# A change to a kernel

A Trainium2 kernel in raw Bass. Each change is traced through the code before it is run; then its result is given, and at the end why.

## The inputs

From the reference program:

~~~python
kernel_name = 'mk_flamingo_gated_d2_seqx_r4_2cb2d4'
~~~

The reference program's inputs, by name, type and shape:

~~~text
x: float32 [4, 512, 512]
ctx_512: float32 [4, 512, 128]
g_xattn: float32 [2]
g_ffn: float32 [2]
L0_xattn_W_k: float32 [128, 128]
L0_xattn_b_k: float32 [128]
L0_xattn_ln_gamma: float32 [512]
L0_xattn_ln_beta: float32 [512]
L0_ffn_w1: float32 [2048, 512]
L0_ffn_b1: float32 [2048]
L0_ffn_ln_g: float32 [2048]
L0_ffn_ln_b: float32 [2048]
L0_ffn_w2: float32 [512, 2048]
L0_ffn_b2: float32 [512]
L1_xattn_q_norm_w: float32 [512]
L1_xattn_k_norm_w: float32 [128]
L1_xattn_w_out: float32 [512, 512]
L1_ffn_gate_w: float32 [2816, 512]
L1_ffn_down_w: float32 [512, 1408]
L1_ffn_gate_norm_w: float32 [512]
L1_ffn_down_norm_w: float32 [1408]
~~~

## The kernel

This version passes the check below. Parts that the changes do not touch are left out, as marked.

~~~python
import concourse.bass as bass
from concourse import mybir
from contextlib import ExitStack
P = 128
BATCH, SEQ, DIM = 4, 512, 512
TILES = SEQ // P
CH = DIM // P
CTX = 128
INNER = 2048
IC = INNER // P
INTER = 1408
NC1 = INTER // P
HEADS, KV_HEADS = 16, 4
GROUP = HEADS // KV_HEADS
HD = DIM // HEADS
MAGIC = 1.5 * 2.0 ** 23
# ... lines 17 to 22 left out
AX = mybir.AxisListType.X
class Tally:
    def __init__(self, sem):
        self.sem, self.base, self.k, self.per, self.turn = sem, 0, 0, 0, None
    def enter(self, turn, per):
        self.base, self.k, self.per, self.turn = self.base + self.k, 0, per, turn
    def leave(self, turns):
        assert self.k == self.per, (self.sem, self.k, self.per)
        self.base, self.k, self.turn = self.base + turns * self.per, 0, None
# ... lines 32 to 34 left out
    def mark(self, instruction):
        instruction.then_inc(self.sem, 1)
        self.k += 1
        return self.value()
def held(engine, sem, value, passed):
    engine.wait_ge(sem, value)
    engine.sem_inc(passed, 1)
def ds(start, size):
    return bass.ds(start, size)
def flamingo(nc, a, out, upto=4):
    ctx = ExitStack()
    with ctx:
        def sb(name, shape, dt=fp32, where=ctx):
            return where.enter_context(nc.sbuf_tensor(name, shape, dt))
        def ps(name, shape, dt=fp32, where=ctx):
            return where.enter_context(nc.psum_tensor(name, shape, dt))
        def sem(name, where=ctx):
            return where.enter_context(nc.semaphore(name))
        xs = sb("xs", [P, BATCH * TILES, DIM])
# ... lines 54 to 87 left out
        else:
            stored = sem("stored_early")
            with nc.Block() as block:
                @block.sync
                def _(sp):
                    sp.dma_start(out_view, xs[:]).then_inc(stored, 16)
                    sp.wait_ge(stored, 16)
        w1.close()
def xattn0(nc, a, ph, sb, ps, sem, g):
    EPS_IN, EPS_SIM = 1e-5, 1e-6
    xs, ident, ident_b, ident_h, ones = g["xs"], g["ident"], g["ident_b"], g["ident_h"], g["ones"]
# ... lines 99 to 102 left out
    def t(name, shape, dt=fp32):
        return sb("a_" + name, shape, dt, ph)
    def s(name):
        return sem("a_" + name, ph)
# ... lines 107 to 113 left out
    xn = t("xn", [P, TILES, DIM])
# ... lines 115 to 120 left out
    mv = t("mv", [P, TILES, 2])
# ... lines 122 to 140 left out
    step = s("dve_step")
# ... lines 142 to 151 left out
    with nc.Block() as block:
        @block.sync
        def _(sp):
            sp.dma_start(xs[:, 0:TILES, :], g["x_view"][:, 0:TILES, :]).then_inc(x0_loaded, 16)
# ... lines 156 to 160 left out
            sp.dma_start(gamma[:], a["gamma"].rearrange("(o n) -> o n", o=1).broadcast_to([P, SEQ])).then_inc(vec_loaded, 16)
            sp.dma_start(beta[:], a["beta"].rearrange("(o n) -> o n", o=1).broadcast_to([P, SEQ])).then_inc(vec_loaded, 16)
            sp.dma_start(xs[:, TILES:, :], g["x_view"][:, TILES:, :]).then_inc(x_loaded, 16)
# ... lines 164 to 166 left out
        def _(dve):
            small = Tally(step)
            def head(b, first):
# ... lines 170 to 175 left out
                nc.vector.tensor_scalar(ve[:], mv[:, :, 1], EPS_IN, None, ALU.add).then_inc(ve_ready, 1)
# ... lines 177 to 183 left out
            def tail(b):
# ... lines 185 to 191 left out
                nc.vector.tensor_scalar(ve2[:], mv2[:, :, 1], EPS_SIM, None, ALU.add).then_inc(ve2_ready, 1)
# ... lines 193 to 230 left out
            last = small.mark(nc.vector.tensor_reduce(wtot[:], wabs[:].rearrange("p (w c) -> p w c", w=2),
                                                      axis=AX, op=ALU.add))
# ... lines 233 to 238 left out
            nc.vector.reciprocal(winv[:], w0_scale[:]).then_inc(w_scale_ready, 1)
# ... lines 240 to 254 left out
        def _(pool):
            pool.wait_ge(consts_ready, 1)
            def inv_sqrt(dst, src, ready, value, done):
                pool.wait_ge(ready, value)
                nc.gpsimd.tensor_tensor(dst[:], src[:], minus_half[:], ALU.pow).then_inc(done, 1)
# ... lines 260 to 280 left out
        def _(act):
            def evacuate(b, first):
# ... lines 283 to 285 left out
                nc.scalar.activation(kvT[:], kv_ps[:], ACT.Identity, bias=bk[:, 0:1]).then_inc(kvT_ready, 1)
# ... lines 287 to 289 left out
                nc.scalar.activation(kv[:].rearrange("p t d -> p (t d)"), kv_ps[:], ACT.Copy).then_inc(kv_ready, 1)
                for c in range(CH):
                    act.wait_ge(xT_done, b * CH + c + 1)
                    nc.scalar.activation(xT[:, c, :], xT_ps[c % 2][:], ACT.Copy).then_inc(xT_ready, 1)
                act.wait_ge(o_done, b + 1)
                nc.scalar.activation(oT[:], o_ps[:], ACT.Copy, scale=float(SEQ) ** -0.5).then_inc(oT_ready, 1)
# ... lines 296 to 317 left out
        def _(pe):
            def project(b, first):
                if not first:
                    pe.wait_ge(kv_ready, b)
                nc.tensor.matmul(kv_ps[:], wkT[:], ctxT[:, ds(b * SEQ, SEQ)], start=True, stop=True).then_inc(kvT_done, 1)
# ... lines 323 to 355 left out
            nc.tensor.matmul(kv_ps[:, 0:2], ones[:], wtot[:], start=True, stop=True).then_inc(wtot_done, 1)
def ffn0(nc, a, ph, sb, ps, sem, g):
    EPS = 1e-5
# ... lines 359 to 364 stand in the diff
        return sem("b_" + name, ph)
    b1 = t("b1", [P, INNER])
    ln_g = t("ln_g", [P, INNER])
    ln_b = t("ln_b", [P, INNER])
    b2g = t("b2g", [P, DIM])
    scale2 = t("scale2", [P, 1])
# ... lines 371 to 377 stand in the diff
    h = t("h", [P, TILES, INNER])
    h2 = t("h2", [P, 2, INNER])
    junk1, junk2 = t("junk1", [P, INNER], bf16), t("junk2", [P, INNER], bf16)
# ... lines 381 to 384 left out
    d2, e2, qs2, dq2 = t("d2", [P, TILES]), t("e2", [P, TILES]), t("qs2", [P, TILES]), t("dq2", [P, TILES])
# ... lines 386 to 388 left out
    t1_ps = ps("b_t1", [P, 2 * DIM], bf16, ph)
    t2_ps = [ps(f"b_t2{k}", [P, HALF], bf16, ph) for k in range(2)]
    y_ps = ps("b_y", [P, DIM], where=ph)
    vec_loaded = s("vec_loaded")
    setup, step, pstep = s("setup"), s("dve_step"), s("pool_step")
    ve_ready, c1_ready = s("ve_ready"), s("c1_ready")
    xq_ready, xqt_done, xqT_ready = s("xq_ready"), s("xqt_done"), s("xqT_ready")
    up_done, z_ready = s("up_done"), s("z_ready")
    silu_done, gelu_done, nmu_ready, css_ready, rstd_ready = (
        s("silu_done"), s("gelu_done"), s("nmu_ready"), s("css_ready"), s("rstd_ready"))
# ... lines 399 to 405 stand in the diff
        def _(sp):
            for dst, name, n in ((b1, "b1", INNER), (ln_g, "ln_g", INNER), (ln_b, "ln_b", INNER), (b2g, "b2", DIM)):
                sp.dma_start(dst[:], a[name].rearrange("(o n) -> o n", o=1).broadcast_to([P, n])).then_inc(vec_loaded, 16)
        @block.vector
        def _(dve):
            small = Tally(step)
            def statistics(b):
                for i in range(TILES):
                    last = small.mark(nc.vector.bn_stats(bn[:, i, :], xs[:, ds(b * TILES + i, 1), :]))
                held(dve, step, last, passed)
                for i in range(TILES):
# ... lines 417 to 430 stand in the diff
                                                          ALU.max, ALU.mult))
                dve.wait_ge(step, last)
# ... lines 433 to 453 stand in the diff
                                               op0=ALU.add, op1=ALU.mult).then_inc(u_ready, 1)
                dve.wait_ge(u_ready, n + 1)
# ... lines 456 to 523 stand in the diff
                held(pool, ssq_ready, n + 1, pool_passed)
                then(nc.gpsimd.tensor_scalar(ra[:, c], ssq[:, c], 1.0 / INNER, EPS, ALU.mult, ALU.add))
                then(nc.gpsimd.tensor_tensor(r2[:, c], ra[:, c], minus_half[:, 0:1], ALU.pow))
                held(pool, mx2_ready, n + 1, pool_passed)
# ... lines 528 to 628 stand in the diff
                at = (i % 2) * DIM
# ... lines 630 to 635 stand in the diff
                        pe.wait_ge(z_ready, 2 * n + k - 1)
                    for m in range(2):
                        for c in range(CH):
                            at = k * HALF + m * DIM
# ... lines 640 to 647 stand in the diff
                        pe.wait_ge(q2T_ready, 2 * n + k - 1)
                    for c in range(IC // 2):
# ... lines 650 to 679 stand in the diff
        g["xs"], g["ident"], g["ident_b"], g["ident_h"], g["gate4"], g["minus_half"])
    AUG = 3 * HD + 1
    KEPT = 1280
    PT_AT = [0, 512, 896, 1152]
    NEXT = BATCH - 1
    def t(name, shape, dt=fp32):
        return sb("c_" + name, shape, dt, ph)
    def s(name):
        return sem("c_" + name, ph)
# ... lines 689 to 697 left out
    bn, mv, vq, cq = t("bn", [P, TILES, 6]), t("mv", [P, TILES, 2]), t("vq", [P, TILES]), t("cq", [P, TILES])
    ksq, kss, vk, ck = t("ksq", [P, TILES, CTX]), t("kss", [P, TILES]), t("vk", [P, TILES]), t("ck", [P, TILES])
    xa, rot, rot2 = t("xa", [P, 2, DIM]), t("rot", [P, 2, DIM]), t("rot2", [P, DIM])
    kaug = t("kaug", [P, TILES, KV_HEADS, AUG + 1], fp16)
    krep = t("krep", [P, TILES, KV_HEADS, GROUP, HD], fp16)
    qhi = t("qhi", [P, TILES, DIM], fp16)
    qaug = t("qaug", [P, TILES, HEADS, AUG + 1], fp16)
    kband = t("kband", [P, KV_HEADS, GROUP, SEQ], fp16)
    kT = t("kT", [P, KV_HEADS, SEQ], fp16)
    qT = t("qT", [P, KV_HEADS, SEQ], fp16)
# ... lines 708 to 714 stand in the diff
    s_ps = [ps(f"c_s{k}", [P, SEQ], where=ph) for k in range(2)]
    av_ps, den_ps = ps("c_av", [P, SEQ], where=ph), ps("c_den", [P, SEQ], where=ph)
    const_loaded, wo_loaded = s("const_loaded"), s("wo_loaded")
    kctx_loaded, vctx_loaded = s("kctx_loaded"), s("vctx_loaded")
    setup, psetup = s("setup"), s("pool_setup")
    step, pstep = s("dve_step"), s("pool_step")
# ... lines 721 to 724 left out
        s("xa_ready"), s("q_ready"), s("qhi_ready"), s("qlo_ready"), s("qhi2_ready"))
    tr_done, tr_read = s("tr_done"), s("tr_read")
    mx_done, mx_read = s("mx_done"), s("mx_read")
# ... lines 728 to 733 stand in the diff
        return b * TR_ALL + unit + 1
    passed, pool_passed = sem("xattn1_passed", ph), sem("xattn1_pool_passed", ph)
    with nc.Block() as block:
        @block.sync
        def _(sp):
            sp.dma_start(cos[:], a["cos"].rearrange("(t p) j -> p t j", p=P)).then_inc(const_loaded, 16)
            sp.dma_start(ssin[:], a["ssin"].rearrange("(t p) j -> p t j", p=P)).then_inc(const_loaded, 16)
            sp.dma_start(qw[:], a["q_w"].rearrange("(o n) -> o n", o=1).broadcast_to([P, DIM])).then_inc(const_loaded, 16)
# ... lines 742 to 748 left out
            with sp.Fori(0, NEXT) as b:
                sp.wait_ge(ka_ready, b + 1)
                sp.dma_start(kctx[:], view[:, ds(b + 1, 1)]).then_inc(kctx_loaded, 16)
                sp.wait_ge(av_done, (b + 1) * KV_HEADS + 2)
                sp.dma_start(vctx[:], view[:, ds(b + 1, 1)]).then_inc(vctx_loaded, 16)
# ... lines 754 to 756 left out
        def _(pool):
# ... lines 758 to 781 left out
            def prepare(b, first):
# ... lines 783 to 794 left out
                nc.gpsimd.tensor_tensor(ksq[:].rearrange("p t c -> p (t c)"), rot2[:], rot[:, 0, :], ALU.add).then_inc(k_ready, 1)
# ... lines 796 to 810 left out
        def _(dve):
            dve.sem_inc(attn_ready, 1)
            small = Tally(step)
            def statistics(b):
# ... lines 815 to 822 left out
                nc.vector.tensor_scalar(vk[:], kss[:], 1.0 / CTX, EPS, ALU.mult, ALU.add).then_inc(vk_ready, 1)
# ... lines 824 to 829 left out
                nc.vector.tensor_scalar(vq[:], mv[:, :, 1], 1.0 + EPS, EPS * EPS, ALU.mult, ALU.add).then_inc(vq_ready, 1)
# ... lines 831 to 873 left out
            def maxima(b, base, units):
                for j in units:
                    grp, i, n = j // 16, j % 16 // 4, j % 4
                    dve.wait_ge(mx_done, base + j + 1)
                    nc.vector.tensor_reduce(mx[:, grp, i, n:n + 1], mx_ps[j % 2][:, 0:(i + 1) * P], axis=AX,
                                            op=ALU.max).then_inc(mx_read, 1)
                    if j % 16 == 15:
                        dve.wait_ge(mx_read, base + j + 1)
                        nc.vector.tensor_scalar(qaug[:, :, grp * GROUP:(grp + 1) * GROUP, AUG - 1], mx[:, grp, :, :],
                                                -1.0, None, ALU.mult).then_inc(shift_ready, 1)
# ... lines 884 to 892 stand in the diff
                    dve.wait_ge(mx_done, base + i + 1)
                    nc.vector.scalar_tensor_tensor(out=x, in0=mx_ps[i % 2][:], scalar=gate4[:, 1:2], in1=x,
                                                   op0=ALU.mult, op1=ALU.add).then_inc(mx_read, 1)
            def attend(b, more):
                base = b * (MX_ALL + TILES) + MX_ALL
                if more:
                    prepare(b + 1)
                divide(b, 0)
                if more:
# ... lines 902 to 928 left out
        def _(act):
            act.sem_inc(exp_done, 2)
            unit = Tally(tr_read)
            def copy_out(dst, half):
                act.wait_ge(tr_done, unit.value() + 1)
                return unit.mark(nc.scalar.activation(dst, half, ACT.Copy))
            def half():
                return tr_ps[unit.k % 2]
            def exponentials(b, grp):
                for n in range(GROUP):
                    for k in range(3):
                        u = (b * KV_HEADS + grp) * 3 * GROUP + n * 3 + k
                        act.wait_ge(s_done, u + 1)
                        if n == 0 and k == 0:
                            act.wait_ge(av_done, b * KV_HEADS + grp + 1)
# ... lines 944 to 949 stand in the diff
                    act.wait_ge(tr_done, b * TR_ALL)
                nc.scalar.activation(kaug[:].rearrange("p t h j -> p (t h) j")[:, :, HD:2 * HD],
                                     ksq[:].rearrange("p t (h j) -> p (t h) j", j=HD), ACT.Copy).then_inc(khi2_ready, 1)
                for grp in range(KV_HEADS):
                    act.wait_ge(tr_done, unit.value() + 1)
                    src = half()
                    for n in range(GROUP):
                        rows = slice(n * HD, (n + 1) * HD)
                        last = nc.scalar.activation(kband[rows, grp, n, :], src[rows, :], ACT.Copy)
# ... lines 959 to 968 left out
            def heads(groups):
                for grp in groups:
                    for n in range(GROUP):
                        h = grp * GROUP + n
                        act.wait_ge(tr_done, unit.value() + 1)
                        unit.mark(nc.scalar.activation(qaT[0:AUG, h, :], half()[0:AUG, :], ACT.Copy))
            def keys():
                for grp in range(KV_HEADS):
                    act.wait_ge(tr_done, unit.value() + 1)
                    unit.mark(nc.scalar.activation(kT[0:AUG, grp, :], half()[0:AUG, :], ACT.Copy))
            def attend(b, more):
                exponentials(b, 0)
                if more:
                    keys_for_maxima(b + 1)
# ... lines 983 to 992 stand in the diff
            keys_for_maxima(0)
            queries_for_maxima(0)
# ... lines 995 to 997 left out
            with act.Fori(0, NEXT) as b:
                unit.enter(b, TR_ALL)
# ... lines 1000 to 1003 left out
        def _(pe):
            pe.sem_inc(av_done, 2)
# ... lines 1006 to 1021 left out
            def heads(b, groups):
# ... lines 1023 to 1025 left out
                for grp in groups:
                    pe.wait_ge(shift_ready, b * KV_HEADS + grp + 1)
# ... lines 1028 to 1033 left out
            def maxima(b, base, units):
                for j in units:
                    grp, i, n = j // 16, j % 16 // 4, j % 4
# ... lines 1037 to 1056 left out
            def weigh(b, grp, kt):
                if kt == 0:
                    if grp == 0:
                        pe.wait_ge(vctx_loaded, 16 * b + 16)
                    pe.wait_ge(exp_done, (b * KV_HEADS + grp + 1) * 3 * GROUP + 2)
                    pe.wait_ge(attn_ready, b * KV_HEADS + grp + 1)
# ... lines 1063 to 1068 left out
                if kt == TILES - 1:
                    last.then_inc(av_done, 1)
            def project(b, base):
                for i in range(TILES):
                    pe.wait_ge(mx_read, base + i - 1)
                    if i == 0:
                        pe.wait_ge(attn_ready, (b + 1) * KV_HEADS + 1)
# ... lines 1076 to 1079 left out
            def attend(b, more):
                base = b * (MX_ALL + TILES) + MX_ALL
                done = 0
# ... lines 1083 to 1127 left out
def weights1(nc, a, ph, sb, ps, sem, g):
# ... lines 1129 to 1139 left out
    step, pstep = sem("w_step", ph), sem("w_pstep", ph)
# ... lines 1141 to 1144 left out
    with nc.Block() as block:
# ... lines 1146 to 1176 left out
        def _(dve):
            dve.wait_ge(wabs_ready, CHUNKS)
            nc.vector.tensor_reduce(wtot[:, 0:1], wabs[:, 0:CH], axis=AX, op=ALU.add).then_inc(wtot_ready, 1)
            nc.vector.tensor_reduce(wtot[:, 1:2], wabs[:, CH:], axis=AX, op=ALU.add).then_inc(wtot_ready, 1)
            dve.wait_ge(wtot_done, 1)
            nc.vector.tensor_scalar(w1_scale[:, 0:1], tot_ps[:, 0:1], 1.0 / (WIDE * DIM), 1e-5, ALU.mult, ALU.max).then_inc(scale_ready, 1)
            nc.vector.tensor_scalar(w1_scale[:, 1:2], tot_ps[:, 1:2], 1.0 / (INTER * DIM), 1e-5, ALU.mult, ALU.max).then_inc(scale_ready, 1)
            dve.wait_ge(scale_ready, 2)
            nc.vector.reciprocal(winv[:], w1_scale[:]).then_inc(inv_ready, 1)
# ... lines 1186 to 1195 left out
def ffn1(nc, a, ph, sb, ps, sem, g):
    EPS = 1e-5
    xs, ident_b, gate4, minus_half, out_view = g["xs"], g["ident_b"], g["gate4"], g["minus_half"], g["out_view"]
# ... lines 1199 to 1201 left out
    TOTAL = BATCH * TILES
    TURN = 6 * P
    def t(name, shape, dt=fp32):
        return sb("d_" + name, shape, dt, ph)
    def s(name):
        return sem("d_" + name, ph)
    gw, dw = t("gw", [P, DIM]), t("dw", [P, INTER])
    scale2, minus_one = t("scale2", [P, 1]), t("minus_one", [P, 1])
    bn, mv = t("bn", [P, TILES, 6]), t("mv", [P, TILES, 2])
    ve, c1 = t("ve", [P, TILES]), t("c1", [P, TILES])
    xn, xq = t("xn", [P, 2, DIM]), t("xq", [P, 2, DIM], bf16)
    mx1, d1, qs1, dq1 = t("mx1", [P, TILES]), t("d1", [P, TILES]), t("qs1", [P, TILES]), t("dq1", [P, TILES])
# ... lines 1214 to 1218 left out
    mx2, m2, d2, qs2, dq2 = (t("mx2", [P, TILES]), t("m2", [P, TILES]), t("d2", [P, TILES]),
# ... lines 1220 to 1225 left out
    y_ps = ps("d_y", [P, DIM], where=ph)
    vec_loaded, setup, step, pstep = s("vec_loaded"), s("setup"), s("dve_step"), s("pool_step")
    ve_ready, c1_ready = s("ve_ready"), s("c1_ready")
    xq_ready, xqt_done, xqT_ready = s("xq_ready"), s("xqt_done"), s("xqT_ready")
    gu_done, sg_ready, gu_read, h_ready = s("gu_done"), s("sg_ready"), s("gu_read"), s("h_ready")
    ssq_ready, r2_ready, h3_ready, mx2_ready, qs2_ready = (
        s("ssq_ready"), s("r2_ready"), s("h3_ready"), s("mx2_ready"), s("qs2_ready"))
    rounded, q2_ready = s("rounded"), s("q2_ready")
    q2t_done, q2T_ready = s("q2t_done"), s("q2T_ready")
    y_done, x_ready, stored = s("y_done"), s("x_ready"), s("stored")
    def past(n, first):
        return not isinstance(n, int) or n >= first
    def valid(n):
        return not isinstance(n, int) or 0 <= n < TOTAL
    passed, pool_passed = s("passed"), s("pool_passed")
    with nc.Block() as block:
        @block.sync
        def _(sp):
            sp.dma_start(gw[:], a["gate_w"].rearrange("(o n) -> o n", o=1).broadcast_to([P, DIM])).then_inc(vec_loaded, 16)
            sp.dma_start(dw[:], a["down_w"].rearrange("(o n) -> o n", o=1).broadcast_to([P, INTER])).then_inc(vec_loaded, 16)
            with sp.Fori(0, TOTAL) as n:
                sp.wait_ge(x_ready, n + 1)
                sp.dma_start(out_view[:, ds(n, 1), :], xs[:, ds(n, 1), :]).then_inc(stored, 16)
            sp.wait_ge(stored, 16 * TOTAL)
        @block.vector
        def _(dve):
            small = Tally(step)
            def statistics(b):
                for i in range(TILES):
                    last = small.mark(nc.vector.bn_stats(bn[:, i, :], xs[:, ds(b * TILES + i, 1), :]))
                held(dve, step, last, passed)
                for i in range(TILES):
                    last = small.mark(nc.vector.bn_aggr(mv[:, i, :], bn[:, i, :]))
                dve.wait_ge(step, last)
                nc.vector.tensor_scalar(ve[:], mv[:, :, 1], 1.0 + EPS, EPS * EPS, ALU.mult, ALU.add).then_inc(ve_ready, 1)
            def quantise(n, i, batch):
                if not valid(n):
                    return
                if i == 0:
                    dve.wait_ge(c1_ready, batch + 1)
# ... lines 1266 to 1282 left out
                nc.vector.tensor_scalar(xq[:, i % 2, :], xn[:, i % 2, :], -MAGIC, None, ALU.add).then_inc(xq_ready, 1)
# ... lines 1284 to 1300 left out
            def largest(n, i):
                if not valid(n):
                    return
                dve.wait_ge(h3_ready, n + 1)
                nc.vector.tensor_reduce(mx2[:, i:i + 1], h3[:, i % 2, :], axis=AX, op=ALU.max,
                                        apply_absolute_value=True).then_inc(mx2_ready, 1)
            def integers(n, i):
                if not valid(n):
                    return
                dve.wait_ge(rounded, n + 1)
                if past(n, 2):
                    dve.wait_ge(q2t_done, 2 * (n - 1))
                nc.vector.tensor_scalar(q2[:, i % 2, :], h3[:, i % 2, :], -MAGIC, None, ALU.add).then_inc(q2_ready, 1)
            def residual(n, i):
                if not valid(n):
                    return
                x = xs[:, ds(n, 1), :]
                dve.wait_ge(y_done, n + 1)
                nc.vector.scalar_tensor_tensor(out=x, in0=y_ps[:], scalar=dq2[:, i:i + 1], in1=x,
                                               op0=ALU.mult, op1=ALU.add).then_inc(x_ready, 1)
            def batch(b):
# ... lines 1322 to 1349 left out
        def _(pool):
# ... lines 1351 to 1357 left out
            def scales(n, c):
                held(pool, mx2_ready, n + 1, pool_passed)
                then(nc.gpsimd.tensor_scalar(m2[:, c], mx2[:, c], 1e-5, 1.0 / QMAX, ALU.max, ALU.mult))
                if past(n, TILES):
                    pool.wait_ge(x_ready, n - TILES + 1)
                small.mark(nc.gpsimd.tensor_tensor(dq2[:, c], m2[:, c], scale2[:], ALU.mult))
                nc.gpsimd.tensor_tensor(qs2[:, c], m2[:, c], minus_one[:], ALU.pow).then_inc(qs2_ready, 1)
            def inputs_scale(b):
                pool.wait_ge(ve_ready, b + 1)
                nc.gpsimd.tensor_tensor(c1[:], ve[:], minus_half[:], ALU.pow).then_inc(c1_ready, 1)
            def batch(b):
                for i in range(TILES):
                    n = b * TILES + i
                    if i == TILES - 1 and not (isinstance(b, int) and b >= BATCH - 1):
                        inputs_scale(b + 1)
                    if valid(n - 1):
                        k = (i - 1) % TILES
                        inverse_rms(n - 1, slice(k, k + 1))
                        scales(n - 1, slice(k, k + 1))
# ... lines 1377 to 1386 left out
        def _(act):
            def gather(n, i):
                if not valid(n):
                    return
                act.wait_ge(xqt_done, n + 1)
                if past(n, 2):
                    act.wait_ge(gu_done, PARTS * (n - 1))
                nc.scalar.activation(xqT[:, i % 2, :, :].rearrange("p c n -> p (c n)"), t1_ps[:], ACT.Copy).then_inc(xqT_ready, 1)
            def silu(n, i, k):
                if not valid(n):
                    return
                part = n * PARTS + k
                act.wait_ge(gu_done, part + 1)
                if past(part, 2):
                    act.wait_ge(h_ready, part - 1)
                nc.scalar.activation(sg[:, k % 2, :], gu_ps[k % 2][:, 0, 0:PART], ACT.Silu,
                                     scale=dq1[:, i:i + 1]).then_inc(sg_ready, 1)
            def squares(n, i):
                if not valid(n):
                    return
                act.wait_ge(h_ready, PARTS * (n + 1))
                if past(n, 1):
                    act.wait_ge(ssq_ready, n)
                nc.scalar.activation(junk[:], h[:, i % 2, :], ACT.Square, accum_out=ssq[:, i:i + 1]).then_inc(ssq_ready, 1)
            def rounding(n, i):
                if not valid(n):
                    return
                act.wait_ge(qs2_ready, n + 1)
                nc.scalar.activation(h3[:, i % 2, :], h3[:, i % 2, :], ACT.Copy, scale=qs2[:, i:i + 1],
                                     bias=MAGIC).then_inc(rounded, 1)
            def gather2(n):
                if not valid(n):
                    return
                for k, (lo, hi) in enumerate(((0, 6), (6, NC1))):
                    act.wait_ge(q2t_done, 2 * n + k + 1)
                    if k == 0 and past(n, 1):
                        act.wait_ge(y_done, n)
                    nc.scalar.activation(q2T[:, lo:hi, :].rearrange("p c n -> p (c n)"), t2_ps[k][:, 0:(hi - lo) * P],
                                         ACT.Copy).then_inc(q2T_ready, 1)
            def batch(b):
                for i in range(TILES):
                    n = b * TILES + i
                    squares(n - 1, (i - 1) % TILES)
                    silu(n, i, 0)
                    gather(n + 1, i + 1)
                    silu(n, i, 1)
                    rounding(n - 2, (i - 2) % TILES)
                    silu(n, i, 2)
                    gather2(n - 3)
                    silu(n, i, 3)
# ... lines 1437 to 1443 left out
        def _(pe):
            def turn_inputs(n, i):
                if not valid(n):
                    return
                pe.wait_ge(xq_ready, n + 1)
                if past(n, 1):
                    pe.wait_ge(xqT_ready, n)
                for c in range(CH):
                    last = nc.tensor.transpose(t1_ps[:, c * P:(c + 1) * P], xq[:, i % 2, c * P:(c + 1) * P], ident_b[:])
                last.then_inc(xqt_done, 1)
            def up(n, i, parts):
# ... lines 1455 to 1468 left out
            def turn_hidden(n, i):
# ... lines 1470 to 1479 left out
            def down(n):
                if not valid(n):
                    return
                if past(n, 1):
                    pe.wait_ge(x_ready, n)
                pe.wait_ge(q2T_ready, 2 * n + 2)
                for c in range(NC1):
                    last = nc.tensor.matmul(y_ps[:], q2T[:, c, :], downq[:, c, :], start=(c == 0), stop=(c == NC1 - 1))
                last.then_inc(y_done, 1)
            def batch(b):
                for i in range(TILES):
                    n = b * TILES + i
                    up(n, i, (0,))
                    turn_inputs(n + 1, i + 1)
                    up(n, i, (1,))
                    turn_hidden(n - 3, (i - 3) % TILES)
                    up(n, i, (2, 3))
                    down(n - 3)
# ... lines 1498 to 1541 left out
~~~

## The check

Each version is built for the chip and then run in the instruction-level simulator with its race detector on. The run must end, and the outputs must be finite and agree with the reference within bounds. A version can fail by a data race, a semaphore race, a deadlock, NaN or inf, wrong values, a read of memory that it has not written, or a refusal by the build. The simulator fills memory that was never written with NaN and refuses most reads of bytes that still belong to an earlier tile.

## Change 1, to the kernel above

~~~diff
--- before.py
+++ after.py
@@ -359,6 +359,7 @@
     xs, ident_b, gate4, minus_half = g["xs"], g["ident_b"], g["gate4"], g["minus_half"]
     w1q, w2q, w0_scale = g["w1q"], g["w2q"], g["w0_scale"]
     HALF = INNER // 2
+    TOTAL = BATCH * TILES
     def t(name, shape, dt=fp32):
         return sb("b_" + name, shape, dt, ph)
     def s(name):
@@ -371,7 +372,7 @@
     minus_one = t("minus_one", [P, 1])
     bn, mv = t("bn", [P, TILES, 6]), t("mv", [P, TILES, 2])
     ve, c1 = t("ve", [P, TILES]), t("c1", [P, TILES])
-    xn, xq = t("xn", [P, DIM]), t("xq", [P, 2, DIM], bf16)
+    xn, xq = t("xn", [P, 2, DIM]), t("xq", [P, 2, DIM], bf16)
     mx1, d1, qs1 = t("mx1", [P, TILES]), t("d1", [P, TILES]), t("qs1", [P, TILES])
     dq1 = t("dq1", [P, TILES])
     xqT = t("xqT", [P, TILES, CH, P], bf16)
@@ -399,7 +400,11 @@
     u_ready, h2_ready, mx2_ready = s("u_ready"), s("h2_ready"), s("mx2_ready")
     ssq_ready, qs2_ready, rounded, q2_ready = s("ssq_ready"), s("qs2_ready"), s("rounded"), s("q2_ready")
     q2t_done, q2T_ready = s("q2t_done"), s("q2T_ready")
-    y_done, x_ready = s("y_done"), s("x_ready")
+    y_done, y_read, x_ready = s("y_done"), s("y_read"), s("x_ready")
+    def past(n, first):
+        return not isinstance(n, int) or n >= first
+    def valid(n):
+        return not isinstance(n, int) or 0 <= n < TOTAL
     passed, pool_passed = sem("ffn0_passed", ph), sem("ffn0_pool_passed", ph)
     with nc.Block() as block:
         @block.sync
@@ -417,14 +422,15 @@
                     last = small.mark(nc.vector.bn_aggr(mv[:, i, :], bn[:, i, :]))
                 dve.wait_ge(step, last)
                 nc.vector.tensor_scalar(ve[:], mv[:, :, 1], 1.0 + EPS, EPS * EPS, ALU.mult, ALU.add).then_inc(ve_ready, 1)
-            def quantise(b, i, first):
-                n = b * TILES + i
+            def quantise(n, i, batch):
+                if not valid(n):
+                    return
                 if i == 0:
-                    dve.wait_ge(c1_ready, b + 1)
-                last = small.mark(nc.vector.tensor_scalar(xn[:], xs[:, ds(n, 1), :], mv[:, i, 0:1], c1[:, i:i + 1],
+                    dve.wait_ge(c1_ready, batch + 1)
+                last = small.mark(nc.vector.tensor_scalar(xn[:, i % 2, :], xs[:, ds(n, 1), :], mv[:, i, 0:1], c1[:, i:i + 1],
                                                           ALU.subtract, ALU.mult))
                 dve.wait_ge(step, last)
-                last = small.mark(nc.vector.tensor_reduce(mx1[:, i:i + 1], xn[:], axis=AX, op=ALU.max,
+                last = small.mark(nc.vector.tensor_reduce(mx1[:, i:i + 1], xn[:, i % 2, :], axis=AX, op=ALU.max,
                                                           apply_absolute_value=True))
                 dve.wait_ge(step, last)
                 last = small.mark(nc.vector.tensor_scalar(d1[:, i:i + 1], mx1[:, i:i + 1], 1e-5, 1.0 / QMAX,
@@ -433,21 +439,23 @@
                 small.mark(nc.vector.tensor_scalar(dq1[:, i:i + 1], d1[:, i:i + 1], w0_scale[:, 0:1], None, ALU.mult))
                 last = small.mark(nc.vector.reciprocal(qs1[:, i:i + 1], d1[:, i:i + 1]))
                 dve.wait_ge(step, last)
-                last = small.mark(nc.vector.tensor_scalar(xn[:], xn[:], qs1[:, i:i + 1], MAGIC, ALU.mult, ALU.add))
-                dve.wait_ge(step, last)
-                if not (first and i < 2):
+                last = small.mark(nc.vector.tensor_scalar(xn[:, i % 2, :], xn[:, i % 2, :], qs1[:, i:i + 1], MAGIC, ALU.mult, ALU.add))
+                dve.wait_ge(step, last)
+                if past(n, 2):
                     dve.wait_ge(xqt_done, n - 1)
-                nc.vector.tensor_scalar(xq[:, i % 2, :], xn[:], -MAGIC, None, ALU.add).then_inc(xq_ready, 1)
-            def biased(b, i):
-                n = b * TILES + i
+                nc.vector.tensor_scalar(xq[:, i % 2, :], xn[:, i % 2, :], -MAGIC, None, ALU.add).then_inc(xq_ready, 1)
+            def biased(n, i):
+                if not valid(n):
+                    return
                 for k in range(2):
                     dve.wait_ge(up_done, 2 * n + k + 1)
                     nc.vector.scalar_tensor_tensor(
                         out=h[:, i, k * HALF:(k + 1) * HALF], in0=up_ps[k][:], scalar=dq1[:, i:i + 1],
                         in1=b1[:, k * HALF:(k + 1) * HALF], op0=ALU.mult, op1=ALU.add).then_inc(z_ready, 1)
-            def affine(b, i, first):
-                n = b * TILES + i
-                if not (first and i < 2):
+            def affine(n, i):
+                if not valid(n):
+                    return
+                if past(n, 2):
                     dve.wait_ge(q2_ready, n - 1)
                 dve.wait_ge(nmu_ready, n + 1)
                 nc.vector.scalar_tensor_tensor(out=h2[:, i % 2, :], in0=h[:, i, :], scalar=nmu[:, i:i + 1], in1=ln_g[:],
@@ -456,68 +464,76 @@
                 dve.wait_ge(rstd_ready, n + 1)
                 nc.vector.scalar_tensor_tensor(out=h2[:, i % 2, :], in0=h2[:, i % 2, :], scalar=rstd[:, i:i + 1],
                                                in1=ln_b[:], op0=ALU.mult, op1=ALU.add).then_inc(h2_ready, 1)
+            def largest(n, i):
+                if not valid(n):
+                    return
                 dve.wait_ge(h2_ready, n + 1)
                 nc.vector.tensor_reduce(mx2[:, i:i + 1], h2[:, i % 2, :], axis=AX, op=ALU.max,
                                         apply_absolute_value=True).then_inc(mx2_ready, 1)
-            def integers(b, i):
-                n = b * TILES + i
+            def integers(n, i):
+                if not valid(n):
+                    return
                 dve.wait_ge(rounded, n + 1)
                 if not isinstance(n, int) or n >= 2:
                     dve.wait_ge(q2t_done, 2 * (n - 1))
                 nc.vector.tensor_scalar(q2[:, i % 2, :], h2[:, i % 2, :], -MAGIC, None, ALU.add).then_inc(q2_ready, 1)
-            def residual(b, i):
-                n = b * TILES + i
+            def residual(n, i):
+                if not valid(n):
+                    return
                 x = xs[:, ds(n, 1), :]
                 dve.wait_ge(y_done, n + 1)
-                last = small.mark(nc.vector.scalar_tensor_tensor(out=x, in0=y_ps[:], scalar=dq2[:, i:i + 1], in1=x,
-                                                                 op0=ALU.mult, op1=ALU.add))
-                dve.wait_ge(step, last)
-                nc.vector.tensor_tensor(x, x, b2g[:], ALU.add).then_inc(x_ready, 1)
-            def back(b, front, first=False):
-                if front:
-                    statistics(b + 1)
-                for i in range(TILES + 2):
-                    if front and i < TILES:
-                        quantise(b + 1, i, False)
-                    if i < TILES:
-                        affine(b, i, first)
-                        if front:
-                            biased(b + 1, i)
-                    if 1 <= i < TILES + 1:
-                        integers(b, i - 1)
-                    if i >= 2:
-                        residual(b, i - 2)
+                nc.vector.scalar_tensor_tensor(out=x, in0=y_ps[:], scalar=dq2[:, i:i + 1], in1=x,
+                                               op0=ALU.mult, op1=ALU.add).then_inc(y_read, 1)
+            def batch(b):
+                for i in range(TILES):
+                    n = b * TILES + i
+                    if i == TILES - 1 and not (isinstance(b, int) and b >= BATCH - 1):
+                        statistics(b + 1)
+                    affine(n - 2, (i - 2) % TILES)
+                    residual(n - 4, i)
+                    integers(n - 3, (i - 3) % TILES)
+                    if i < TILES - 1:
+                        quantise(n + 1, i + 1, b)
+                    else:
+                        quantise(n + 1, 0, b + 1)
+                    biased(n, i)
+                    largest(n - 2, (i - 2) % TILES)
+            dve.sem_inc(y_read, TILES)
             nc.vector.memset(minus_one[:], -1.0).then_inc(setup, 1)
             dve.wait_ge(vec_loaded, 64)
             nc.vector.tensor_scalar(b2g[:], b2g[:], gate4[:, 2:3], None, ALU.mult).then_inc(setup, 1)
             nc.vector.tensor_scalar(scale2[:], w0_scale[:, 1:2], gate4[:, 2:3], None, ALU.mult).then_inc(setup, 1)
             dve.wait_ge(setup, 3)
             statistics(0)
-            for i in range(TILES):
-                quantise(0, i, True)
-                biased(0, i)
-            back(0, True, True)
+            quantise(0, 0, 0)
+            batch(0)
             with dve.Fori(1, BATCH - 1) as b:
-                small.enter(b - 1, 8 + TILES * 6 + TILES)
-                back(b, True)
+                small.enter(b - 1, 8 + TILES * 6)
+                batch(b)
                 small.leave(BATCH - 2)
-            back(BATCH - 1, False)
+            batch(BATCH - 1)
+            batch(BATCH)
         @block.gpsimd
         def _(pool):
             small = Tally(pstep)
             def inputs_scale(b):
                 pool.wait_ge(ve_ready, b + 1)
                 nc.gpsimd.tensor_tensor(c1[:], ve[:], minus_half[:], ALU.pow).then_inc(c1_ready, 1)
-            def mean(b, i):
-                held(pool, gelu_done, b * TILES + i + 1, pool_passed)
+            def mean(n, i):
+                if not valid(n):
+                    return
+                held(pool, gelu_done, n + 1, pool_passed)
                 nc.gpsimd.tensor_scalar(nmu[:, i:i + 1], hsum[:, i:i + 1], -1.0 / INNER, 0.0, ALU.mult, ALU.add).then_inc(nmu_ready, 1)
-            def deviation(b, i):
-                held(pool, css_ready, b * TILES + i + 1, pool_passed)
+            def deviation(n, i):
+                if not valid(n):
+                    return
+                held(pool, css_ready, n + 1, pool_passed)
                 last = small.mark(nc.gpsimd.tensor_scalar(va[:, i:i + 1], css[:, i:i + 1], 1.0 / INNER, EPS, ALU.mult, ALU.add))
                 pool.wait_ge(pstep, last)
                 nc.gpsimd.tensor_tensor(rstd[:, i:i + 1], va[:, i:i + 1], minus_half[:, 0:1], ALU.pow).then_inc(rstd_ready, 1)
-            def scales(b, i):
-                n = b * TILES + i
+            def scales(n, i):
+                if not valid(n):
+                    return
                 c = slice(i, i + 1)
                 def then(ins):
                     held(pool, pstep, small.mark(ins), pool_passed)
@@ -528,101 +544,105 @@
                 then(nc.gpsimd.tensor_scalar(m2[:, c], mx2[:, c], r2[:, c], 1e-5, ALU.mult, ALU.max))
                 then(nc.gpsimd.tensor_scalar(d2[:, c], m2[:, c], 1.0 / QMAX, 0.0, ALU.mult, ALU.add))
                 then(nc.gpsimd.tensor_tensor(e2[:, c], d2[:, c], minus_one[:], ALU.pow))
-                if not isinstance(n, int) or n >= TILES:
-                    pool.wait_ge(x_ready, n - TILES + 1)
+                pool.wait_ge(y_read, n + 1)
                 small.mark(nc.gpsimd.tensor_tensor(dq2[:, c], d2[:, c], scale2[:], ALU.mult))
                 nc.gpsimd.tensor_tensor(qs2[:, c], e2[:, c], r2[:, c], ALU.mult).then_inc(qs2_ready, 1)
-            def back(b, front):
-                if front:
-                    inputs_scale(b + 1)
-                mean(b, 0)
-                for i in range(TILES + 1):
-                    if i + 1 < TILES:
-                        mean(b, i + 1)
-                    if i < TILES:
-                        deviation(b, i)
-                    if i >= 1:
-                        scales(b, i - 1)
+            def rounding(n, i):
+                if not valid(n):
+                    return
+                held(pool, qs2_ready, n + 1, pool_passed)
+                nc.gpsimd.tensor_scalar(h2[:, i % 2, :], h2[:, i % 2, :], qs2[:, i:i + 1], MAGIC,
+                                        ALU.mult, ALU.add).then_inc(rounded, 1)
+            def output_bias(n):
+                if not valid(n):
+                    return
+                x = xs[:, ds(n, 1), :]
+                pool.wait_ge(y_read, n + 1 + TILES)
+                nc.gpsimd.tensor_tensor(x, x, b2g[:], ALU.add).then_inc(x_ready, 1)
+            def batch(b):
+                for i in range(TILES):
+                    n = b * TILES + i
+                    if i == TILES - 1 and not (isinstance(b, int) and b >= BATCH - 1):
+                        inputs_scale(b + 1)
+                    mean(n - 1, (i - 1) % TILES)
+                    deviation(n - 1, (i - 1) % TILES)
+                    output_bias(n - 4)
+                    scales(n - 2, (i - 2) % TILES)
+                    rounding(n - 2, (i - 2) % TILES)
             pool.wait_ge(setup, 3)
             inputs_scale(0)
-            back(0, True)
+            batch(0)
             with pool.Fori(1, BATCH - 1) as b:
                 small.enter(b - 1, TILES * 7)
-                back(b, True)
+                batch(b)
                 small.leave(BATCH - 2)
-            back(BATCH - 1, False)
+            batch(BATCH - 1)
+            batch(BATCH)
+            pool.wait_ge(x_ready, TOTAL)
         @block.scalar
         def _(act):
-            def gather(b, i):
-                n = b * TILES + i
+            def gather(n, i):
+                if not valid(n):
+                    return
                 act.wait_ge(xqt_done, n + 1)
                 if not isinstance(n, int) or n >= TILES:
                     act.wait_ge(up_done, 2 * (n - TILES + 1))
                 nc.scalar.activation(xqT[:, i, :, :].rearrange("p c n -> p (c n)"), t1_ps[:, (i % 2) * DIM:(i % 2 + 1) * DIM],
                                      ACT.Copy).then_inc(xqT_ready, 1)
-            def silu(b, i):
-                n = b * TILES + i
+            def silu(n, i):
+                if not valid(n):
+                    return
                 act.wait_ge(z_ready, 2 * n + 2)
                 nc.scalar.activation(h[:, i, :], h[:, i, :], ACT.Silu).then_inc(silu_done, 1)
-            def gelu(b, i):
-                n = b * TILES + i
+            def gelu(n, i):
+                if not valid(n):
+                    return
                 act.wait_ge(silu_done, n + 1)
                 nc.scalar.activation(h[:, i, :], h[:, i, :], ACT.Gelu, accum_out=hsum[:, i:i + 1]).then_inc(gelu_done, 1)
-            def spread(b, i):
-                n = b * TILES + i
+            def spread(n, i):
+                if not valid(n):
+                    return
                 act.wait_ge(nmu_ready, n + 1)
                 if not isinstance(n, int) or n >= 1:
                     act.wait_ge(css_ready, n)
                 nc.scalar.activation(junk1[:], h[:, i, :], ACT.Square, bias=nmu[:, i:i + 1],
                                      accum_out=css[:, i:i + 1]).then_inc(css_ready, 1)
-            def squares(b, i):
-                n = b * TILES + i
+            def squares(n, i):
+                if not valid(n):
+                    return
                 act.wait_ge(h2_ready, n + 1)
                 if not isinstance(n, int) or n >= 1:
                     act.wait_ge(ssq_ready, n)
                 nc.scalar.activation(junk2[:], h2[:, i % 2, :], ACT.Square, accum_out=ssq[:, i:i + 1]).then_inc(ssq_ready, 1)
-            def rounding(b, i):
-                n = b * TILES + i
-                act.wait_ge(qs2_ready, n + 1)
-                nc.scalar.activation(h2[:, i % 2, :], h2[:, i % 2, :], ACT.Copy, scale=qs2[:, i:i + 1],
-                                     bias=MAGIC).then_inc(rounded, 1)
-            def gather2(b, i):
-                n = b * TILES + i
+            def gather2(n):
+                if not valid(n):
+                    return
                 for k in range(2):
                     act.wait_ge(q2t_done, 2 * n + k + 1)
                     if k == 0 and (not isinstance(n, int) or n >= 1):
                         act.wait_ge(y_done, n)
                     nc.scalar.activation(q2T[:, k * IC // 2:(k + 1) * IC // 2, :].rearrange("p c n -> p (c n)"), t2_ps[k][:],
                                          ACT.Copy).then_inc(q2T_ready, 1)
-            def back(b, front):
-                gelu(b, 0)
-                for i in range(TILES + 2):
-                    if i >= 2:
-                        gather2(b, i - 2)
-                    if front and i < TILES:
-                        gather(b + 1, i)
-                    if i + 1 < TILES:
-                        gelu(b, i + 1)
-                    if i < TILES:
-                        spread(b, i)
-                    if 1 <= i < TILES + 1:
-                        squares(b, i - 1)
-                        rounding(b, i - 1)
-                if front:
-                    for i in range(TILES):
-                        silu(b + 1, i)
-            for i in range(TILES):
-                gather(0, i)
-            for i in range(TILES):
-                silu(0, i)
-            back(0, True)
+            def batch(b):
+                for i in range(TILES):
+                    n = b * TILES + i
+                    gelu(n - 1, (i - 1) % TILES)
+                    spread(n - 1, (i - 1) % TILES)
+                    gather2(n - 3)
+                    squares(n - 2, (i - 2) % TILES)
+                    gather(n + 1, (i + 1) % TILES)
+                    silu(n, i)
+            gather(0, 0)
+            batch(0)
             with act.Fori(1, BATCH - 1) as b:
-                back(b, True)
-            back(BATCH - 1, False)
+                batch(b)
+            batch(BATCH - 1)
+            batch(BATCH)
         @block.tensor
         def _(pe):
-            def up(b, i):
-                n = b * TILES + i
+            def turn_inputs(n, i):
+                if not valid(n):
+                    return
                 pe.wait_ge(xq_ready, n + 1)
                 if not isinstance(n, int) or n >= 2:
                     pe.wait_ge(xqT_ready, n - 1)
@@ -630,6 +650,9 @@
                 for c in range(CH):
                     last = nc.tensor.transpose(t1_ps[:, at + c * P:at + (c + 1) * P], xq[:, i % 2, c * P:(c + 1) * P], ident_b[:])
                 last.then_inc(xqt_done, 1)
+            def up(n, i):
+                if not valid(n):
+                    return
                 pe.wait_ge(xqT_ready, n + 1)
                 for k in range(2):
                     if not isinstance(n, int) or n >= 1:
@@ -640,8 +663,9 @@
                             last = nc.tensor.matmul(up_ps[k][:, m * DIM:(m + 1) * DIM], xqT[:, i, c, :],
                                                     w1q[:, c, at:at + DIM], start=(c == 0), stop=(c == CH - 1))
                     last.then_inc(up_done, 1)
-            def turn(b, i):
-                n = b * TILES + i
+            def turn_hidden(n, i):
+                if not valid(n):
+                    return
                 pe.wait_ge(q2_ready, n + 1)
                 for k in range(2):
                     if not isinstance(n, int) or n >= 1:
@@ -650,30 +674,30 @@
                         at = k * HALF + c * P
                         last = nc.tensor.transpose(t2_ps[k][:, c * P:(c + 1) * P], q2[:, i % 2, at:at + P], ident_b[:])
                     last.then_inc(q2t_done, 1)
-            def down(b, i):
-                n = b * TILES + i
+            def down(n):
+                if not valid(n):
+                    return
                 if not isinstance(n, int) or n >= 1:
-                    pe.wait_ge(x_ready, n)
+                    pe.wait_ge(y_read, n + TILES)
                 for k in range(2):
                     pe.wait_ge(q2T_ready, 2 * n + k + 1)
                     for c in range(IC // 2):
                         cc = k * IC // 2 + c
                         last = nc.tensor.matmul(y_ps[:], q2T[:, cc, :], w2q[:, cc, :], start=(cc == 0), stop=(cc == IC - 1))
                 last.then_inc(y_done, 1)
-            def back(b, front):
-                for i in range(TILES + 2):
-                    if i >= 2:
-                        down(b, i - 2)
-                    if front and i < TILES:
-                        up(b + 1, i)
-                    if 1 <= i < TILES + 1:
-                        turn(b, i - 1)
-            for i in range(TILES):
-                up(0, i)
-            back(0, True)
+            def batch(b):
+                for i in range(TILES):
+                    n = b * TILES + i
+                    up(n, i)
+                    turn_hidden(n - 3, (i - 3) % TILES)
+                    turn_inputs(n + 1, (i + 1) % TILES)
+                    down(n - 3)
+            turn_inputs(0, 0)
+            batch(0)
             with pe.Fori(1, BATCH - 1) as b:
-                back(b, True)
-            back(BATCH - 1, False)
+                batch(b)
+            batch(BATCH - 1)
+            batch(BATCH)
 def xattn1(nc, a, ph, sb, ps, sem, g):
     EPS = 1e-5
     xs, ident, ident_b, ident_h, gate4, minus_half = (
@@ -708,7 +732,7 @@
     qaT = t("qaT", [P, HEADS, SEQ], fp16)
     mx = t("mx", [P, KV_HEADS, TILES, GROUP])
     probs = t("probs", [P, 2, GROUP, KEPT])
-    rden = t("rden", [P, SEQ])
+    den = t("den_sb", [P, SEQ])
     attnT = t("attnT", [P, CH, SEQ])
     tr_ps = [ps(f"c_tr{k}", [P, DIM], fp16, ph) for k in range(2)]
     mx_ps = [ps(f"c_mx{k}", [P, SEQ], where=ph) for k in range(2)]
@@ -728,6 +752,7 @@
     shift_ready = s("shift_ready")
     s_done, exp_done = s("s_done"), s("exp_done")
     av_done, attn_ready = s("av_done"), s("attn_ready")
+    den_copied = s("den_copied")
     TR_KREP, TR_Q, TR_H01, TR_K, TR_H23, TR_ALL = 0, 4, 8, 16, 20, 28
     MX_ALL = KV_HEADS * TILES * GROUP
     def tr_after(b, unit):
@@ -884,9 +909,10 @@
             def divide(b, grp):
                 done = b * KV_HEADS + grp + 1 + 2
                 dve.wait_ge(av_done, done)
-                last = small.mark(nc.vector.reciprocal(rden[:], den_ps[:]))
-                dve.wait_ge(step, last)
-                nc.vector.tensor_tensor(attnT[:, grp, :], av_ps[:], rden[:], ALU.mult).then_inc(attn_ready, 1)
+                dve.wait_ge(den_copied, b * KV_HEADS + grp + 1)
+                last = small.mark(nc.vector.reciprocal(den[:], den[:]))
+                dve.wait_ge(step, last)
+                nc.vector.tensor_tensor(attnT[:, grp, :], av_ps[:], den[:], ALU.mult).then_inc(attn_ready, 1)
             def residual(b, base):
                 for i in range(TILES):
                     x = xs[:, ds(b * TILES + i, 1), :]
@@ -944,6 +970,11 @@
                         size = 512 if k == 0 else 384
                         nc.scalar.activation(probs[:, grp % 2, n, PT_AT[k]:PT_AT[k] + size], s_ps[(n * 3 + k) % 2][:, 0:size],
                                              ACT.Exp).then_inc(exp_done, 1)
+            def copy_sums(b, grp):
+                done = b * KV_HEADS + grp + 1
+                act.wait_ge(av_done, done + 2)
+                act.wait_ge(attn_ready, done)
+                nc.scalar.activation(den[:], den_ps[:], ACT.Copy).then_inc(den_copied, 1)
             def keys_for_maxima(b):
                 act.wait_ge(k_ready, b + 1)
                 if not isinstance(b, int):
@@ -983,10 +1014,15 @@
                 exponentials(b, 1)
                 if more:
                     queries_for_maxima(b + 1)
+                copy_sums(b, 0)
                 exponentials(b, 2)
+                copy_sums(b, 1)
                 exponentials(b, 3)
+                copy_sums(b, 2)
                 if more:
                     heads((0, 1))
+                copy_sums(b, 3)
+                if more:
                     keys()
                     heads((2, 3))
             act.wait_ge(setup, 1)
~~~

### Trace

1. The hunks in order.
- ffn0 names: `TOTAL` is 16; `xn` becomes [P, 2, DIM]; semaphore `y_read`; `past` and `valid`.
- DVE: stages take a tile number n; `largest` is split from `affine`; `residual` increments `y_read` and leaves the bias; new `batch`; `sem_inc(y_read, TILES)`; tally 8 + 24.
- Pool: guards; `scales` waits on `y_read`; new `rounding` (h2, qs2) and `output_bias` (xs, b2g); a last wait on `x_ready`.
- ACT: `rounding` removed; new order.
- PE: `up` is split into `turn_inputs` and `up`; `down` waits on `y_read`; new order.
- xattn1: `rden` becomes `den`, same size; semaphore `den_copied`; ACT `copy_sums` copies `den_ps`; `divide` works in place.

2. Orders in ffn0, for trip n:
- DVE: statistics (only i = 3), affine(n-2), residual(n-4), integers(n-3), quantise(n+1), biased(n), largest(n-2).
- Pool: inputs_scale, mean(n-1), deviation(n-1), output_bias(n-4), scales(n-2), rounding(n-2).
- ACT: gelu(n-1), spread(n-1), gather2(n-3), squares(n-2), gather(n+1), silu(n).
- PE: up(n), turn_hidden(n-3), turn_inputs(n+1), down(n-3).

3. Coverage. `batch(0)` has n = 0..3, the loop 4..11, `batch(3)` 12..15, `batch(4)` 16..19. Residual takes 0 at n = 4 and 15 at n = 19. Scales takes 15 at n = 17, down 15 at n = 18, output_bias 15 at n = 19. In the loop the smallest index is n-4 = 0, so the always-true `valid` is harmless. quantise(16) returns before its c1 wait. Each stage covers 0..15 once.

4. Tallies. DVE marks 8 in statistics and 6 per quantise (xn, mx1, d1, dq1, qs1, xn), which gives 32 = `8 + TILES * 6`; residual no longer marks. Pool marks 1 in deviation, 5 by `then` and 1 for dq2, hence 7 per tile. Both asserts hold.

5. `y_read`. The start adds 4, so after residual(m) it is m+5. scales(m) waits m+1, which is residual(m-4), the last reader of that dq2 slot; for m = 3 the value 4 comes from the start. down(1) waits 5, which is residual(0). output_bias(15) waits 20, which is residual(15). All increments come from DVE, and the start precedes the residuals by many waits. Counts agree.

6. Does the trip order deadlock? affine(n-2) needs mean, deviation and spread of n-2, all in trip n-1. residual(n-4) needs down(n-4), PE trip n-1. integers(n-3) needs rounding(n-3), Pool trip n-1, which needs largest(n-3), DVE trip n-1. quantise(n+1) needs xqt_done n, which is turn_inputs(n-1), PE trip n-2. biased(n) needs up(n), which needs gather(n) of ACT trip n-1. At i = 3 Pool opens with inputs_scale, and DVE opens with the statistics it needs. gather2(n-3) needs turn_hidden(n-3), after up(n) and integers(n-3). down(n-3) needs gather2(n-3) and residual(n-4), neither of which waits for later PE work. gather(n+1) needs turn_inputs(n+1), which needs quantise(n+1), ahead of biased(n) on DVE. scales(n-2) needs squares(n-2) and largest(n-2) of trip n; neither depends on Pool's later work in that trip. No cycle.

7. Is there a bank conflict in `t1_ps`? It is 1024 bf16, 2048 bytes, so both halves share one bank, and the Trainium skill's PSUM page counts a collision by bank and quadrant, not by address. PE writes turn_inputs(n+1) after up(n), which passed `pe.wait_ge(xqT_ready, n + 1)`, so gather(n) has finished. gather(n+1) waits xqt_done n+2. The next write follows up(n+1), which waits for gather(n+1). The two never overlap. `t2_ps` is one bank per k, guarded by q2T_ready; `y_ps` by y_read; `up_ps[k]` by z_ready.

8. h2 under Pool `rounding`. It writes after `held(pool, qs2_ready, n + 1, pool_passed)`, and qs2 came after ssq_ready and mx2_ready, so ACT and DVE have finished reading. integers waits `rounded`; affine(n+2) waits q2_ready n+1 before reusing the slot. The operands are fp32 in SBUF with a [P,1] scalar, as in the m2 line, so no PSUM access by Pool.

9. Other reused slots. `h`: biased(n) overwrites tile n-4, read by affine(n-4), whose u_ready was waited for, and by spread(n-4), which precedes the overwrite through rstd. `xqT`: gather waits up(m-4). `nmu` and `css`: mean(n+4) waits a gelu that descends from biased(n+4), after affine(n); spread(n+4) waits mean(n+4), after deviation(n) on Pool. `mv`, `c1`: statistics(b+1) comes after quantise of tile 3, whose reads were waited on by `step`. `xn` keeps the tile's parity, since TILES is even.

10. `output_bias` and xs. It waits residual(n) by y_read, and b2g by `setup` 3. Statistics reads only the next batch's tiles. The wait on `x_ready` of 16 closes the last add before xattn1. The add has the operands that DVE had, both in SBUF.

11. `den`, with G = 4b + grp. copy_sums(G) waits av_done G+3, the sums of G, and attn_ready G+1, which with the start of 1 is divide(G-1) finished reading `den`. divide(G) waits den_copied G+1. PE's next write to den_ps waits `attn_ready` for divide(G), which follows the copy. ACT reads den_ps while DVE may read av_ps; each is a full 2 KiB bank. Data are ordered.

12. Can copy_sums stall ACT? copy_sums(b,0) waits av_done 4b+3, exactly what exponentials(b,2) waited already. copy_sums(b,1) likewise matches exponentials(b,3). The attn_ready values are those that weigh of the same group waits. DVE runs prepare(b+1) before divide(b,0), so ACT's queries before copy_sums(b,0) are not held by that divide. copy_sums(b,2) and (b,3) are new stops before `heads` and `keys`; they need weigh(b,2) ahead of more than two head transposes in PE's order, and weigh(b,3) ahead of the key ones. PE's attend and the rest of DVE's are left out, so this does not close on printed lines, nor does any printed line show a cycle.

13. Space: `xn` grows by 2 KiB per partition; `den` does not grow. Small.

14. The forecast is a pass. The riskiest new access is Pool's in-place write of h2, closed by the `held` on qs2_ready. What remains is the unprinted order of PE in xattn1, where a deadlock would be the failure.

Verdict before the run: it passes the check (chance of passing: 80 in 100).

### Result

The version passed the check.

## Why change 1 passed

A near version failed with a data race:

~~~text
RaceCondition: Single-core race (core 0)
WRITE(b_xn) without proper synchronization with prior op READ(b_xn) which is DVE instruction #199, but this WRITE is only synchronized with DVE instructions through #198.
Prior Instruction I-659 : DVE TensorScalarPtr wait:S[b_dve_step]>=14 out=[dt.bfloat16@b_xq_set:[[1024, 128], [1, 512]]] in=[dt.float32@b_xn_set:[[512, 128], [1, 512]], -12582912] op0=AluOpType.add reverse0=False op1=AluOpType.bypass reverse1=False apply_transpose=False is_tensor_scalar_addr=False is_scalar_tensor_tensor=False is_tensor_tensor_scan=False negate_second_output=False  update:S[b_xq_ready]++1
[cut]
~~~

From that version to this one (the hunks that bear on the fault; 4 others are left out):

~~~diff
--- before.py
+++ after.py
@@ -373,5 +373,5 @@
     bn, mv = t("bn", [P, TILES, 6]), t("mv", [P, TILES, 2])
     ve, c1 = t("ve", [P, TILES]), t("c1", [P, TILES])
-    xn, xq = t("xn", [P, DIM]), t("xq", [P, 2, DIM], bf16)
+    xn, xq = t("xn", [P, 2, DIM]), t("xq", [P, 2, DIM], bf16)
     mx1, d1, qs1 = t("mx1", [P, TILES]), t("d1", [P, TILES]), t("qs1", [P, TILES])
     dq1 = t("dq1", [P, TILES])
@@ -428,8 +428,8 @@
                 if i == 0:
                     dve.wait_ge(c1_ready, batch + 1)
-                last = small.mark(nc.vector.tensor_scalar(xn[:], xs[:, ds(n, 1), :], mv[:, i, 0:1], c1[:, i:i + 1],
+                last = small.mark(nc.vector.tensor_scalar(xn[:, i % 2, :], xs[:, ds(n, 1), :], mv[:, i, 0:1], c1[:, i:i + 1],
                                                           ALU.subtract, ALU.mult))
                 dve.wait_ge(step, last)
-                last = small.mark(nc.vector.tensor_reduce(mx1[:, i:i + 1], xn[:], axis=AX, op=ALU.max,
+                last = small.mark(nc.vector.tensor_reduce(mx1[:, i:i + 1], xn[:, i % 2, :], axis=AX, op=ALU.max,
                                                           apply_absolute_value=True))
                 dve.wait_ge(step, last)
@@ -440,9 +440,9 @@
                 last = small.mark(nc.vector.reciprocal(qs1[:, i:i + 1], d1[:, i:i + 1]))
                 dve.wait_ge(step, last)
-                last = small.mark(nc.vector.tensor_scalar(xn[:], xn[:], qs1[:, i:i + 1], MAGIC, ALU.mult, ALU.add))
+                last = small.mark(nc.vector.tensor_scalar(xn[:, i % 2, :], xn[:, i % 2, :], qs1[:, i:i + 1], MAGIC, ALU.mult, ALU.add))
                 dve.wait_ge(step, last)
                 if past(n, 2):
                     dve.wait_ge(xqt_done, n - 1)
-                nc.vector.tensor_scalar(xq[:, i % 2, :], xn[:], -MAGIC, None, ALU.add).then_inc(xq_ready, 1)
+                nc.vector.tensor_scalar(xq[:, i % 2, :], xn[:, i % 2, :], -MAGIC, None, ALU.add).then_inc(xq_ready, 1)
             def biased(n, i):
                 if not valid(n):
~~~

The place most easily broken is `xn` in ffn0. The last read of a tile, `nc.vector.tensor_scalar(xq[:, i % 2, :], xn[:, i % 2, :], -MAGIC, ...)`, increments only `xq_ready`, on which DVE never waits; it is not marked on `step`. The near version had one `xn`. Its message names that read ("READ(b_xn)", the `xq` instruction) and a later WRITE(b_xn) ordered only through #198, while the read is #199. Likely the writer is the next tile's first `tensor_scalar`; the cut message does not print it.

With `xn` as [P, 2, DIM], tile n+1 writes the other half. The same half is rewritten at tile n+2, and between them quantise(n+1) passes `dve.wait_ge(xqt_done, n - 1)` taken at its own index, that is xqt_done n: turn_inputs(n-1) is done. For tile n itself, DVE passes biased(n+0) before quantise(n+2): `dve.wait_ge(up_done, 2 * n + k + 1)` needs up(n), which follows turn_inputs(n), which waited `xq_ready` n+1. So the read of tile n is complete before its half is rewritten.

The rule, from the message: on DVE, a same-engine overwrite needs a wait that covers the earlier read, or an explicit drain, between the two. The old kernel ran `biased(0, i)` between its first quantises; its later ones had `biased(b + 1, i)` there, giving the same chain.

On a chip. No chip run of this version is shown, and a pass in the simulator leaves that open.

The trace in hindsight. The forecast was right. Its `xn` check, in step 9, stops at "whose reads were waited on by `step`" and "`xn` keeps the tile's parity". The first is said of `mv` and `c1`, where it holds; for `xn` the step names no wait that closes the reuse, and the chain through `biased` is not given. The real risk was therefore passed over, though other reuses were closed properly.

Step 12 is right that its question "does not close on printed lines"; the result settles it: no deadlock over `copy_sums`. Step 11 has a slip without consequence in "ACT reads den_ps while DVE may read av_ps": copy_sums(G) waits until divide(G-1) has finished, and divide(G) waits for `den_copied`, so on the printed lines the two reads never overlap.

To carry over. When stages are reordered so that a buffer's next write moves closer to its last read, check that a wait or an explicit drain covers that read, even when both run on one engine.
